# A change to a kernel

A Trainium2 kernel in Tile. Each change is traced through the code before it is run; then its result is given, and at the end why.

## The inputs

The reference program's inputs, by name, type and shape:

~~~text
x: float32 [4, 1024, 512]
ctx_768: float32 [4, 1024, 384]
L0_xattn_Wq: float32 [512, 1024]
L0_xattn_Wk: float32 [384, 1024]
L0_xattn_Wv: float32 [384, 1024]
L0_xattn_Wo: float32 [1024, 512]
L0_xattn_bo: float32 [512]
L0_xattn_gamma: float32 [512]
L0_xattn_beta: float32 [512]
L1_xattn_norm_w: float32 [512]
L1_xattn_wq: float32 [512, 512]
L1_xattn_wkv: float32 [384, 1024]
L1_xattn_wout: float32 [512, 512]
~~~

## The kernel

This version passes the check below. Lines that stand in the diff are not repeated here, as marked.

~~~python
# ... lines 1 to 4 stand in the diff
from concourse import mybir
from concourse._compat import with_exitstack
from concourse.masks import make_identity
F32 = mybir.dt.float32
F32R = mybir.dt.float32r
AF = mybir.ActivationFunctionType
ALU = mybir.AluOpType
AX = mybir.AxisListType
P = 128
S = 1024
NT = S // P
DQ = 512
NQ = DQ // P
DC = 384
NC_ = DC // P
H = 16
HD0 = 64
INNER = H * HD0
NPAIR = INNER // P
HD1 = 32
NGRP = DQ // P
# ... lines 26 to 31 stand in the diff
    nc = tc.nc
    x, c = a["x"], a["ctx_768"]
    B = x.shape[0]
# ... lines 35 to 46 stand in the diff
    nc.gpsimd.memset(ones, 1.0)
    nhalf = const.tile([P, 16], F32, name="nhalf")
    nc.gpsimd.memset(nhalf, -0.5)
    cols = const.tile([P, 3, NQ], F32, name="cols")
    for i, n in enumerate(("gamma", "beta", "norm_w")):
        nc.scalar.dma_start(cols[:, i, :], a[n])
    bo = const.tile([P, DQ], F32, name="bo")
    nc.scalar.dma_start(bo, a["bo"].partition_broadcast(P))
    cos = const.tile([P, NT, HD1], F32, name="cos")
    nc.scalar.dma_start(cos, a["cos"])
    sin = const.tile([P, NT, HD1], F32, name="sin")
    nc.scalar.dma_start(sin, a["sin"])
    def move(o, i):
        nc.sync.dma_start(o.bitcast(F32), i.bitcast(F32))
    def rsqrt(o, v):
        nc.gpsimd.tensor_tensor(o, v, nhalf[:, : v.shape[1]], ALU.pow)
    def split(hi, lo, src):
# ... lines 64 to 74 stand in the diff
                nc.sync.dma_start(raw[:, : n * P].rearrange("p (n m) -> p n m", n=n), src)
            else:
                n = 4
                nc.sync.dma_start(raw, a[name][i * P : (i + 1) * P, j * 512 : (j + 1) * 512])
            split(w[:, 0, : n * P], w[:, 1, : n * P], raw[:, : n * P])
            kept[key] = dram.tile([P, 2, n * P], F32R, name=f"d_{key}")
            move(kept[key], w[:, :, : n * P])
# ... lines 82 to 192 stand in the diff
                nc.vector.bn_aggr(mv[:, t, :], st)
            nc.vector.tensor_scalar(ve, mv[:, :, 1], 1.0, EPS, ALU.mult, ALU.add)
            rsqrt(rs, ve)
# ... lines 196 to 391 stand in the diff
    emb = np.concatenate([freqs, freqs], axis=-1)
    cos, sin = np.cos(emb).astype(np.float32), np.sin(emb).astype(np.float32)
    sin[:, : HD1 // 2] *= -1
    return [np.ascontiguousarray(v.reshape(NT, P, HD1).transpose(1, 0, 2)) for v in (cos, sin)]
def kernel(**inputs):
    import concourse.bacc as bacc
    from concourse.bass_utils import run_bass_kernel_spmd as run
    def by_feature(v):
        return np.ascontiguousarray(np.asarray(v).reshape(NQ, P).T)
    L0, L1 = "L0_xattn_", "L1_xattn_"
    given = {n: np.ascontiguousarray(inputs[n]) for n in ("x", "ctx_768")}
    given |= {n: np.ascontiguousarray(inputs[L0 + n]) for n in ("Wq", "Wk", "Wv", "Wo", "bo")}
    given |= {n: by_feature(inputs[L0 + n]) for n in ("gamma", "beta")}
    given |= {n: np.ascontiguousarray(inputs[L1 + n]) for n in ("wq", "wkv", "wout")}
    given["norm_w"] = by_feature(inputs[L1 + "norm_w"])
    given["cos"], given["sin"] = _rope_tables()
    nc = bacc.Bacc("TRN2", target_bir_lowering=False, num_devices=1)
    arrays = {f"in_{n}_dram": v for n, v in given.items()}
    aps = {n: nc.dram_tensor(f"in_{n}_dram", v.shape, F32, kind="ExternalInput").ap() for n, v in given.items()}
    out = nc.dram_tensor("out_0_dram", given["x"].shape, F32, kind="ExternalOutput").ap()
    with tile.TileContext(nc, schedule_with_timeline_sim=True) as tc:
        xattn_kernel(tc, aps, out)
    r = run(nc, [arrays], core_ids=[0])
    return r.results[0]["out_0_dram"]
~~~

## The check

Each version is built for the chip and then run in the instruction-level simulator with its race detector on. The run must end, and the outputs must be finite and agree with the reference within bounds. A version can fail by a data race, a semaphore race, a deadlock, NaN or inf, wrong values, a read of memory that it has not written, or a refusal by the build. The simulator fills memory that was never written with NaN and refuses most reads of bytes that still belong to an earlier tile. Tile gives a tile its slot at its first write; tiles of one tag take their slots in the order in which the code first writes them, while other ready work may be reordered; a deadlock over slots is found when the kernel is built. The race detector takes semaphore waits and drains, with what follows from them, as order. Queue order serves between TensorE's matmuls and transposes, except in the row-tile case below; on another engine it does not order a compute instruction's write after an earlier compute instruction's read, whatever the distance. It also counts as data races, when nothing orders them, two engines on one PSUM bank and 32-partition quadrant, reads included; two matmuls from different row tiles of one tiling mode into one bank and quadrant; and two Pool instructions in which different Q7 cores both read or both write the same 16 partitions, the cores being counted from each operand's start partition. A wait on an engine's compute instruction covers its earlier compute instructions. Most reads of SBUF or PSUM bytes last written under another tensor's name are refused, padding included.

## Change 1, to the kernel above

~~~diff
--- before.py
+++ after.py
@@ -1,4 +1,5 @@
 from contextlib import ExitStack
+from itertools import chain
 import numpy as np
 import concourse.bass as bass
 import concourse.tile as tile
@@ -26,6 +27,8 @@
 EPS = 1e-5
 EPS_L2 = 1e-12
 QB = 256
+BUFS = {"stk": 5, "qst": 4, "e4": 8, "wo": 2, "os": 1, "hT": 4, "w": 2, "w3": 3, "raw": 1, "f0": 1, "f1": 2, "p4": 4, "in": 2}
+R0, R1 = (0.5, 0), 1.3
 SCALE1 = float(np.sqrt(np.float32(HD1)))
 @with_exitstack
 def xattn_kernel(ctx: ExitStack, tc: tile.TileContext, a: dict, out: bass.AP):
@@ -35,12 +38,19 @@
     const = ctx.enter_context(tc.tile_pool(name="const", bufs=1))
     sb = ctx.enter_context(tc.tile_pool(name="sb", bufs=2))
     dram = ctx.enter_context(tc.tile_pool(name="dram", bufs=1, space=bass.MemoryType.DRAM))
-    ps_s = ctx.enter_context(tc.tile_pool(name="ps_s", bufs=2, space=bass.MemoryType.PSUM))
-    ps_1 = ctx.enter_context(tc.tile_pool(name="ps_1", bufs=4, space=bass.MemoryType.PSUM))
-    def bank(name):
-        return ps_1.tile([P, 512], F32, tag="bank", name=name)
-    def t2(name, dt=F32):
-        return sb.tile([P, 512], dt, tag="t2", bufs=12, name=name)
+    psum = ctx.enter_context(tc.tile_pool(name="psum", bufs=2, space=bass.MemoryType.PSUM))
+    halves = []
+    def bank(name, tag):
+        if tag == "s":
+            if not halves:
+                two = psum.tile([P, 2, 512], F32, tag=tag, name=name)
+                halves.extend((two[:, 1, :], two[:, 0, :]))
+            return halves.pop()
+        return psum.tile([P, 512], F32, tag=tag, bufs={"pe": 3, "acc": 1}[tag], name=name)
+    def pair_(name, tag, dt=F32):
+        return sb.tile([P, 2, 512], dt, tag=tag, bufs=BUFS[tag], name=name)
+    def one(name, tag):
+        return sb.tile([P, 512], F32, tag=tag, bufs=BUFS[tag], name=name)
     ident = const.tile([P, P], F32, name="ident")
     make_identity(nc, ident)
     ones = const.tile([P, HD0], F32, name="ones")
@@ -64,11 +74,11 @@
         nc.scalar.copy(hi, src)
         nc.vector.tensor_sub(lo, src, hi)
     kept = {}
-    def weight(b, name, i, j=0):
+    def weight(b, name, i, tag, j=0):
         key = f"{name}_{i}_{j}"
-        w = sb.tile([P, 2, 512], F32R, tag="w", bufs=5, name=f"w_{key}_{b}")
+        w = pair_(f"w_{key}_{b}", tag, F32R)
         if key not in kept:
-            raw = t2(f"raw_{key}")
+            raw = one(f"raw_{key}", "raw")
             if name in ("Wq", "Wk"):
                 n = NQ if name == "Wq" else NC_
                 src = a[name][:, i * P : (i + 1) * P].rearrange("(n p) m -> p n m", p=P)
@@ -82,111 +92,55 @@
         else:
             move(w[:, :, : kept[key].shape[2]], kept[key])
         return w
-    def product(pp, terms, first=True, last=True):
+    def product(pp, terms):
         n = len(terms)
         for i, (lh, ll, rh, rl) in enumerate(terms):
-            nc.tensor.matmul(pp, lh, rh, start=first and i == 0, stop=False)
+            nc.tensor.matmul(pp, lh, rh, start=i == 0, stop=False)
             nc.tensor.matmul(pp, lh, rl, start=False, stop=False)
-            nc.tensor.matmul(pp, ll, rh, start=False, stop=last and i == n - 1)
-    def rotated(b, t, pp, dst, name):
+            nc.tensor.matmul(pp, ll, rh, start=False, stop=i == n - 1)
+    def by_columns(w, m, rhs, n):
+        s = [slice(k * m, (k + 1) * m) for k in range(n)]
+        return [(w[:, 0, s[k]], w[:, 1, s[k]], *rhs[k]) for k in range(n)]
+    def rotated(b, t, pp, dst, name, tag, acc):
         hd = HD1 // 2
         def heads(ap):
             return ap.rearrange("p (h d) -> p h d", d=HD1)
         def spread(ap):
             return ap.to_broadcast([P, H, ap.shape[2]])
         c_, s_ = cos[:, t : t + 1, :], sin[:, t : t + 1, :]
-        u = t2(f"{name}_u")
-        w = t2(f"{name}_w")
+        uw = pair_(f"{name}_uw", tag)
+        u, w = uw[:, 0, :], uw[:, 1, :]
         nc.vector.tensor_mul(heads(u), heads(pp), spread(c_))
         nc.vector.tensor_mul(heads(w)[:, :, :hd], heads(pp)[:, :, hd:], spread(s_[:, :, :hd]))
         nc.vector.tensor_mul(heads(w)[:, :, hd:], heads(pp)[:, :, :hd], spread(s_[:, :, hd:]))
         nc.gpsimd.tensor_add(u, u, w)
         nc.scalar.activation(w, u, AF.Square)
-        ss = sb.tile([P, H], F32, tag="ss", bufs=2, name=f"{name}_s")
+        ss = sb.tile([P, H], F32, tag="ss", bufs=4, name=f"{name}_s")
         nc.vector.tensor_reduce(ss, heads(w), AX.X, ALU.add)
-        sm = sb.tile([P, H], F32, tag="sm", bufs=2, name=f"{name}_m")
+        sm = sb.tile([P, H], F32, tag="sm", bufs=4, name=f"{name}_m")
         nc.vector.tensor_scalar_max(sm, ss, EPS_L2 * EPS_L2)
-        ri = sb.tile([P, H], F32, tag="ri", bufs=2, name=f"{name}_r")
+        ri = sb.tile([P, H], F32, tag="ri", bufs=4, name=f"{name}_r")
         rsqrt(ri, sm)
         nc.vector.tensor_mul(heads(w), heads(u), ri.unsqueeze(2).to_broadcast([P, H, HD1]))
-        pt = bank(f"{name}_t")
-        for g in range(NGRP):
-            nc.tensor.transpose(pt[:, g * P : (g + 1) * P], w[:, g * P : (g + 1) * P], ident)
-        hi, lo = t2(f"{name}_hi", F32R), t2(f"{name}_lo", F32R)
-        split(hi, lo, pt)
-        for i, v in enumerate((hi, lo)):
-            move(
-                dst[i, :, :, t * P : (t + 1) * P].rearrange("g p s -> p g s"),
-                v.rearrange("p (g s) -> p g s", g=NGRP),
-            )
-    def context_side(b):
-        kd = [dram.tile([2, P, S], F32R, name=f"k0_{b}_{p}") for p in range(NPAIR)]
-        vd = dram.tile([NPAIR, P, NT, P], F32, name=f"v0_{b}")
-        kd1 = dram.tile([2, NGRP, P, S], F32R, name=f"k1_{b}")
-        vd1 = dram.tile([NGRP, P, NT, P], F32, name=f"v1_{b}")
-        ct = []
-        for h in range(2):
-            raw = []
-            for t in range(4):
-                raw.append(t2(f"c_{b}_{h}_{t}"))
-                r0 = (4 * h + t) * P
-                nc.sync.dma_start(raw[t][:, :DC], c[b, r0 : r0 + P, :])
-            hi = sb.tile([P, NC_, 512], F32R, tag="ctx", bufs=4, name=f"ch_{b}_{h}")
-            lo = sb.tile([P, NC_, 512], F32R, tag="ctx", bufs=4, name=f"cl_{b}_{h}")
-            for k in range(NC_):
-                pp = bank(f"ptc_{b}_{h}_{k}")
-                for t in range(4):
-                    nc.tensor.transpose(pp[:, t * P : (t + 1) * P], raw[t][:, k * P : (k + 1) * P], ident)
-                split(hi[:, k, :], lo[:, k, :], pp)
-            ct.append((hi, lo))
-        for p in range(NPAIR):
-            w = weight(b, "Wk", p)
-            for h in range(2):
-                pp = bank(f"pk_{b}_{p}_{h}")
-                product(
-                    pp,
-                    [
-                        (w[:, 0, k * P : (k + 1) * P], w[:, 1, k * P : (k + 1) * P], ct[h][0][:, k, :], ct[h][1][:, k, :])
-                        for k in range(NC_)
-                    ],
+        def rest():
+            pt = bank(f"{name}_t", acc)
+            for g in range(NGRP):
+                nc.tensor.transpose(pt[:, g * P : (g + 1) * P], w[:, g * P : (g + 1) * P], ident)
+            hl = pair_(f"{name}_hl", tag, F32R)
+            split(hl[:, 0, :], hl[:, 1, :], pt)
+            for i in range(2):
+                move(
+                    dst[i, :, :, t * P : (t + 1) * P].rearrange("g p s -> p g s"),
+                    hl[:, i, :].rearrange("p (g s) -> p g s", g=NGRP),
                 )
-                for i, v in enumerate(nat(pp, f"k0_{b}_{p}_{h}")):
-                    move(kd[p][i, :, h * 512 : (h + 1) * 512], v)
-        def tokens(name, j, finish):
-            w = [weight(b, name, k, j) for k in range(NC_)]
-            for t in range(NT):
-                pp = bank(f"p{name}_{b}_{j}_{t}")
-                s = slice((t % 4) * P, (t % 4 + 1) * P)
-                product(
-                    pp,
-                    [
-                        (ct[t // 4][0][:, k, s], ct[t // 4][1][:, k, s], w[k][:, 0, :], w[k][:, 1, :])
-                        for k in range(NC_)
-                    ],
-                )
-                finish(t, pp)
-        def keep_v(dst, name):
-            def finish(t, pp):
-                v = t2(f"{name}_{t}")
-                nc.any.tensor_copy(v, pp)
-                nc.sync.dma_start(dst[:, :, t, :].rearrange("n p f -> p n f"), v.rearrange("p (n f) -> p n f", f=P))
-            return finish
-        for j in range(2):
-            tokens("Wv", j, keep_v(vd[4 * j : 4 * j + 4], f"v0_{b}_{j}"))
-        tokens("wkv", 0, lambda t, pp: rotated(b, t, pp, kd1, f"k1_{b}_{t}"))
-        tokens("wkv", 1, keep_v(vd1, f"v1_{b}"))
-        return kd, vd, kd1, vd1
-    def nat(pp, name):
-        hi, lo = t2(f"{name}_hi", F32R), t2(f"{name}_lo", F32R)
-        split(hi, lo, pp)
-        return hi, lo
-    def norm_T(b, h, layer, xt):
+        return rest
+    def norm_T(b, h, layer, xt, tag, hTtag, acc):
         n = f"{layer}_{b}_{h}"
-        rs = sb.tile([P, 4], F32, tag="rs", bufs=2, name=f"rs{n}")
-        ve = sb.tile([P, 4], F32, tag="ve", bufs=2, name=f"ve{n}")
-        xh = [t2(f"xh{n}_{t}") for t in range(4)]
+        rs = sb.tile([P, 4], F32, tag=f"rs{layer}", bufs=2, name=f"rs{n}")
+        ve = sb.tile([P, 4], F32, tag=f"ve{layer}", bufs=2, name=f"ve{n}")
+        mv = sb.tile([P, 4, 2], F32, tag=f"mv{layer}", bufs=2, name=f"mv{n}")
         if layer == 0:
-            mv = sb.tile([P, 4, 2], F32, tag="mv", bufs=2, name=f"mv{n}")
+            xh = xt
             for t in range(4):
                 st = sb.tile([P, 6], F32, tag="st", bufs=2, name=f"st{n}_{t}")
                 nc.vector.bn_stats(st, xt[t])
@@ -196,196 +150,333 @@
             for t in range(4):
                 nc.vector.tensor_scalar(xh[t], xt[t], mv[:, t, 0:1], rs[:, t : t + 1], ALU.subtract, ALU.mult)
         else:
-            ss = sb.tile([P, 4], F32, tag="mv", bufs=2, name=f"mv{n}")
+            xp = [pair_(f"xh{n}_{t}", tag) for t in range(2)]
+            xh = [xp[t // 2][:, t % 2, :] for t in range(4)]
             for t in range(4):
-                nc.scalar.activation(xh[t], xt[t], AF.Square, accum_out=ss[:, t : t + 1])
-            nc.vector.tensor_scalar(ve, ss, 1.0 / DQ, EPS, ALU.mult, ALU.add)
+                nc.scalar.activation(xh[t], xt[t], AF.Square, accum_out=mv[:, t, 0:1])
+            nc.vector.tensor_scalar(ve, mv[:, :, 0], 1.0 / DQ, EPS, ALU.mult, ALU.add)
             rsqrt(rs, ve)
             for t in range(4):
                 nc.vector.tensor_scalar_mul(xh[t], xt[t], rs[:, t : t + 1])
-        res = []
-        for k in range(NQ):
-            pp = bank(f"pth{n}_{k}")
-            for t in range(4):
-                nc.tensor.transpose(pp[:, t * P : (t + 1) * P], xh[t][:, k * P : (k + 1) * P], ident)
-            full = t2(f"hf{n}_{k}")
-            if layer == 0:
-                nc.vector.tensor_scalar(full, pp, cols[:, 0, k : k + 1], cols[:, 1, k : k + 1], ALU.mult, ALU.add)
-            else:
-                nc.vector.tensor_scalar_mul(full, pp, cols[:, 2, k : k + 1])
-            hT = sb.tile([P, 2, 512], F32R, tag="hT", bufs=5, name=f"hT{n}_{k}")
-            split(hT[:, 0, :], hT[:, 1, :], full)
-            res.append(hT)
-        return res
-    def query_side0(b):
-        qd = [dram.tile([2, P, S], F32R, name=f"q0_{b}_{p}") for p in range(NPAIR)]
+        def rest(res):
+            for k in range(NQ):
+                pp = bank(f"pth{n}_{k}", acc)
+                for t in range(4):
+                    nc.tensor.transpose(pp[:, t * P : (t + 1) * P], xh[t][:, k * P : (k + 1) * P], ident)
+                hT = pair_(f"hT{n}_{k}", hTtag, F32R)
+                full = one(f"hf{n}_{k}", f"f{layer}")
+                if layer == 0:
+                    nc.vector.tensor_scalar(full, pp, cols[:, 0, k : k + 1], cols[:, 1, k : k + 1], ALU.mult, ALU.add)
+                else:
+                    nc.vector.tensor_scalar_mul(full, pp, cols[:, 2, k : k + 1])
+                split(hT[:, 0, :], hT[:, 1, :], full)
+                res.append((hT[:, 0, :], hT[:, 1, :]))
+        return rest
+    class Given:
+        def __init__(g, b):
+            g.layer0 = False
+            g.q0 = [dram.tile([2, P, S], F32R, name=f"q0_{b}_{p}") for p in range(NPAIR)]
+            g.k0 = [dram.tile([2, P, S], F32R, name=f"k0_{b}_{p}") for p in range(NPAIR)]
+            g.v0 = dram.tile([P, NT, INNER], F32, name=f"v0_{b}")
+            g.k1 = dram.tile([2, NGRP, P, S], F32R, name=f"k1_{b}")
+            g.v1 = dram.tile([P, NT, DQ], F32, name=f"v1_{b}")
+    def given(b, g):
+        def keep(pp, dst, h, name):
+            hl = pair_(name, "p4", F32R)
+            split(hl[:, 0, :], hl[:, 1, :], pp)
+            move(dst[:, :, h * 512 : (h + 1) * 512].rearrange("i p s -> p i s"), hl)
+        def load(src, h, width, name):
+            tiles = [pair_(f"{name}_{b}_{h}_{t}", "in") for t in range(2)]
+            for t in range(2):
+                r0 = (4 * h + 2 * t) * P
+                nc.sync.dma_start(tiles[t][:, :, :width], src[b, r0 : r0 + 2 * P, :].rearrange("(t p) d -> p t d", p=P))
+            return [tiles[t // 2][:, t % 2, :] for t in range(4)]
+        ct = []
+        raw = [load(c, h, DC, "c") for h in range(2)]
+        yield
         for h in range(2):
-            xt = [t2(f"x0_{b}_{h}_{t}") for t in range(4)]
-            for t in range(4):
-                r0 = (4 * h + t) * P
-                nc.sync.dma_start(xt[t], x[b, r0 : r0 + P, :])
-            hT = norm_T(b, h, 0, xt)
+            hi = sb.tile([P, NC_, 512], F32R, tag="ctx", bufs=4, name=f"ch_{b}_{h}")
+            lo = sb.tile([P, NC_, 512], F32R, tag="ctx", bufs=4, name=f"cl_{b}_{h}")
+            for k in range(NC_):
+                pp = bank(f"ptc_{b}_{h}_{k}", "pe")
+                for t in range(4):
+                    nc.tensor.transpose(pp[:, t * P : (t + 1) * P], raw[h][t][:, k * P : (k + 1) * P], ident)
+                split(hi[:, k, :], lo[:, k, :], pp)
+            ct.append([(hi[:, k, :], lo[:, k, :]) for k in range(NC_)])
+            yield
+        hT = [[], []]
+        def norm(h):
+            later = norm_T(b, h, 0, load(x, h, DQ, "x0"), None, "hT", "pe")
+            yield
+            later(hT[h])
+            yield
+        def K():
             for p in range(NPAIR):
-                w = weight(b, "Wq", p)
-                pp = bank(f"pq_{b}_{p}_{h}")
-                product(
-                    pp,
-                    [
-                        (w[:, 0, k * P : (k + 1) * P], w[:, 1, k * P : (k + 1) * P], hT[k][:, 0, :], hT[k][:, 1, :])
-                        for k in range(NQ)
-                    ],
-                )
-                for i, v in enumerate(nat(pp, f"q0_{b}_{p}_{h}")):
-                    move(qd[p][i, :, h * 512 : (h + 1) * 512], v)
-        return qd
-    def stack0(src, order, name):
-        s = sb.tile([P, 2, S], F32R, tag="stk", bufs=5, name=name)
+                w = weight(b, "Wk", p, "w")
+                for h in range(2):
+                    pp = bank(f"pk_{b}_{p}_{h}", "pe")
+                    product(pp, by_columns(w, P, ct[h], NC_))
+                    keep(pp, g.k0[p], h, f"k0_{b}_{p}_{h}")
+                    yield
+        def Q(h):
+            for p in range(NPAIR):
+                w = weight(b, "Wq", p, "w")
+                pp = bank(f"pq_{b}_{p}_{h}", "pe")
+                product(pp, by_columns(w, P, hT[h], NQ))
+                keep(pp, g.q0[p], h, f"q0_{b}_{p}_{h}")
+                yield
+        def tokens(name, j, finish):
+            w = [weight(b, name, k, "w3", j) for k in range(NC_)]
+            for t in range(NT):
+                pp = bank(f"p{name}_{b}_{j}_{t}", "pe")
+                s = slice((t % 4) * P, (t % 4 + 1) * P)
+                c_ = ct[t // 4]
+                product(pp, [(c_[k][0][:, s], c_[k][1][:, s], w[k][:, 0, :], w[k][:, 1, :]) for k in range(NC_)])
+                yield from finish(t, pp)
+        def keep_v(dst, name):
+            two = [None]
+            def finish(t, pp):
+                if t % 2 == 0:
+                    two[0] = pair_(f"{name}_{t}", "p4")
+                nc.any.tensor_copy(two[0][:, t % 2, :], pp)
+                if t % 2 == 1:
+                    nc.sync.dma_start(dst[:, t - 1 : t + 1, :], two[0])
+                yield
+            return finish
+        def V(j):
+            return tokens("Wv", j, keep_v(g.v0[:, :, j * 512 : (j + 1) * 512], f"v0_{b}_{j}"))
+        def K1():
+            rest = []
+            def finish(t, pp):
+                rest.append(rotated(b, t, pp, g.k1, f"k1_{b}_{t}", "p4", "pe"))
+                yield
+                if t:
+                    rest[t - 1]()
+            yield from tokens("wkv", 0, finish)
+            yield
+            rest[-1]()
+        V1 = tokens("wkv", 1, keep_v(g.v1, f"v1_{b}"))
+        n0, n1 = norm(0), norm(1)
+        k0 = K()
+        run(n0, 1)
+        for i in range(16):
+            if i == 6:
+                run(n0, 1)
+                yield
+                run(n1, 1)
+            run(k0, 1)
+            yield
+        if b == 0:
+            yield from turns(Q(0), V(0))
+            run(n1, 1)
+            yield from turns(Q(1), V(1))
+            g.layer0 = True
+            yield from K1()
+            yield from V1
+        else:
+            yield from turns(Q(0), K1())
+            yield from V(0)
+            run(n1, 1)
+            yield from turns(Q(1), chain(V(1), V1))
+            g.layer0 = True
+    def stack0(src, heads, tok, order, name, tag):
+        s = sb.tile([P, len(heads), tok.stop - tok.start], F32R, tag=tag, bufs=BUFS[tag], name=name)
+        r = slice(heads[0] * HD0, (heads[-1] + 1) * HD0)
         for i, part in enumerate(order):
-            move(s[i * HD0 : (i + 1) * HD0], src[part].rearrange("(j d) s -> d j s", d=HD0))
+            move(s[i * HD0 : (i + 1) * HD0], src[part, r, tok].rearrange("(j d) s -> d j s", d=HD0))
         return s
-    def attend0(b, qd, kd, vd):
-        xt = []
+    def attend0(b, g, xt):
         for t in range(NT):
             xt.append(sb.tile([P, DQ], F32, tag="x", bufs=8, name=f"x_{b}_{t}"))
             nc.sync.dma_start(xt[t], x[b, t * P : (t + 1) * P, :])
             nc.gpsimd.tensor_add(xt[t], xt[t], bo)
         for p in range(NPAIR):
-            pair0(b, p, qd[p], kd[p], vd[p], xt)
-        return xt
-    def pair0(b, p, qd, kd, vd, xt):
+            yield from pair0(b, p, g, xt)
+    def pair0(b, p, g, xt):
         n = f"{b}_{p}"
-        qs = stack0(qd, (0, 1), f"qs_{n}")
-        ks = [stack0(kd, (0, 1), f"ks_{n}"), stack0(kd, (1, 0), f"kx_{n}")]
+        ks = [stack0(g.k0[p], (j,), slice(0, S), (0, 1), f"ks_{n}_{j}", "stk") for j in range(2)]
         v = sb.tile([P, NT, P], F32, tag="v", bufs=2, name=f"v_{n}")
-        nc.sync.dma_start(v, vd)
-        wo = weight(b, "Wo", p)
+        nc.sync.dma_start(v, g.v0[:, :, p * P : (p + 1) * P])
+        wo = weight(b, "Wo", p, "wo")
         r = [slice(j * HD0, (j + 1) * HD0) for j in range(2)]
         for qb in range(S // QB):
-            eT = [sb.tile([P, NT, QB], F32, tag="wide", bufs=4, name=f"eT_{n}_{qb}_{j}") for j in range(2)]
-            rT = bank(f"rT_{n}_{qb}")
+            if qb % 2 == 0:
+                tok = slice(qb * QB, (qb + 2) * QB)
+                qs = [stack0(g.q0[p], (0, 1), tok, (o, 1 - o), f"q{o}_{n}_{qb}", "qst") for o in range(2)]
+            eT = [
+                [sb.tile([P, 4, QB], F32, tag="e4", bufs=BUFS["e4"], name=f"eT_{n}_{qb}_{j}_{g_}") for g_ in range(2)]
+                for j in range(2)
+            ]
+            rT = None
             for i in range(QB // P):
-                q0 = qb * QB + i * P
+                q0 = (qb % 2) * QB + i * P
                 rb = sb.tile([P, P], F32, tag="rb", bufs=2, name=f"rb_{n}_{qb}_{i}")
+                li = sb.tile([P, 2], F32, tag="li", bufs=4, name=f"li_{n}_{qb}_{i}")
                 for j in range(2):
-                    sc = ps_s.tile([P, S], F32, tag="s", name=f"s0_{n}_{qb}_{i}_{j}")
+                    sc = psum.tile([P, S], F32, tag="s", name=f"s0_{n}_{qb}_{i}_{j}")
                     for o in range(2):
                         for kb in range(2):
                             nc.tensor.matmul(
                                 sc[:, kb * 512 : (kb + 1) * 512],
-                                qs[:, j, q0 : q0 + P],
-                                ks[o][:, j, kb * 512 : (kb + 1) * 512],
+                                qs[o][:, j, q0 : q0 + P],
+                                ks[j][:, 0, kb * 512 : (kb + 1) * 512],
                                 start=o == 0,
                                 stop=o == 1,
                             )
                     m = sb.tile([P, 1], F32, tag="m", bufs=4, name=f"m_{n}_{qb}_{i}_{j}")
                     nc.vector.tensor_reduce(m, sc, AX.X, ALU.max, negate=True)
-                    e = sb.tile([P, S], F32, tag="e", bufs=3, name=f"e0_{n}_{qb}_{i}_{j}")
+                    e = sb.tile([P, S], F32, tag="e4", bufs=BUFS["e4"], name=f"e0_{n}_{qb}_{i}_{j}")
                     l = sb.tile([P, 1], F32, tag="l", bufs=4, name=f"l_{n}_{qb}_{i}_{j}")
                     nc.scalar.activation(e, sc, AF.Exp, bias=m, accum_out=l)
-                    li = sb.tile([P, 1], F32, tag="li", bufs=4, name=f"li_{n}_{qb}_{i}_{j}")
-                    nc.vector.reciprocal(li, l)
-                    nc.gpsimd.tensor_scalar(rb[:, r[j]], ones, li, HD0**-0.5, ALU.mult, ALU.mult)
-                    for g in range(2):
-                        pp = bank(f"pe_{n}_{qb}_{i}_{j}_{g}")
+                    nc.vector.reciprocal(li[:, j : j + 1], l)
+                    nc.gpsimd.tensor_scalar(rb[:, r[j]], ones, li[:, j : j + 1], HD0**-0.5, ALU.mult, ALU.mult)
+                    for g_ in range(2):
+                        pp = bank(f"pe_{n}_{qb}_{i}_{j}_{g_}", "pe")
                         for k in range(4):
                             nc.tensor.transpose(
-                                pp[:, k * P : (k + 1) * P], e[:, (4 * g + k) * P : (4 * g + k + 1) * P], ident
+                                pp[:, k * P : (k + 1) * P], e[:, (4 * g_ + k) * P : (4 * g_ + k + 1) * P], ident
                             )
-                        to = eT[j][:, 4 * g : 4 * g + 4, i * P : (i + 1) * P]
+                        to = eT[j][g_][:, :, i * P : (i + 1) * P]
                         of = pp.rearrange("p (k q) -> p k q", q=P)
-                        if g == 0:
+                        if g_ == 0:
                             nc.vector.tensor_copy(to, of)
                         else:
                             nc.scalar.copy(to, of)
-                nc.tensor.transpose(rT[:, i * P : (i + 1) * P], rb, ident)
-            rs = t2(f"rTs_{n}_{qb}")
-            nc.scalar.copy(rs[:, :QB], rT[:, :QB])
-            av = bank(f"av_{n}_{qb}")
+                rT = rT if i else bank(f"rT_{n}_{qb}", "pe")
+                nc.tensor.transpose(
+                    rT[:, i * P : (i + 1) * P], rb, ident
+                )
+            vals = one(f"vals_{n}_{qb}", "f1")[:, :QB]
+            nc.scalar.copy(vals, rT[:, :QB])
+            av = bank(f"av_{n}_{qb}", "acc")
             for k in range(NT):
                 for j in range(2):
-                    nc.tensor.matmul(av[r[j], :QB], v[:, k, r[j]], eT[j][:, k, :], start=k == 0, stop=k == NT - 1)
-            vals = t2(f"vals_{n}_{qb}")
-            nc.vector.tensor_mul(vals[:, :QB], av[:, :QB], rs[:, :QB])
+                    nc.tensor.matmul(
+                        av[r[j], :QB], v[:, k, r[j]], eT[j][k // 4][:, k % 4, :], start=k == 0, stop=k == NT - 1
+                    )
+            nc.vector.tensor_mul(vals, av[:, :QB], vals)
             vs = sb.tile([P, 2, QB], F32R, tag="vs", bufs=2, name=f"vs_{n}_{qb}")
-            split(vs[:, 0, :], vs[:, 1, :], vals[:, :QB])
+            split(vs[:, 0, :], vs[:, 1, :], vals)
             add_projection(vs, wo, xt[qb * 2 : qb * 2 + 2], f"po0_{n}_{qb}")
-    def add_projection(vs, w, xt, name):
-        for i, x_ in enumerate(xt):
-            pp = bank(f"{name}_{i}")
+            yield
+    def add_projection(vs, w, xt, name, tag="acc", first=0):
+        for i, x_ in enumerate(xt, first):
+            pp = bank(f"{name}_{i}", tag)
             s = slice(i * P, (i + 1) * P)
             product(pp, [(vs[:, 0, s], vs[:, 1, s], w[:, 0, :], w[:, 1, :])])
             nc.vector.tensor_add(x_, x_, pp)
-    def query_side1(b, xt):
-        qd = dram.tile([2, NGRP, P, S], F32R, name=f"q1_{b}")
+    def turns(*steps):
+        steps = list(steps)
+        while steps:
+            for s in list(steps):
+                if next(s, "end") == "end":
+                    steps.remove(s)
+                else:
+                    yield
+    def query1(b, xt, qd):
+        w = [weight(b, "wq", k, "e4") for k in range(NQ)]
+        rest = []
         for h in range(2):
-            hT = norm_T(b, h, 1, xt[4 * h : 4 * h + 4])
-            w = [weight(b, "wq", k) for k in range(NQ)]
+            hT = []
+            later = norm_T(b, h, 1, xt[4 * h : 4 * h + 4], "qst", "e4", "s")
+            yield
+            later(hT)
+            yield
             for t in range(4):
-                pp = bank(f"pq1_{b}_{h}_{t}")
+                pp = bank(f"pq1_{b}_{h}_{t}", "s")
                 s = slice(t * P, (t + 1) * P)
-                product(pp, [(hT[k][:, 0, s], hT[k][:, 1, s], w[k][:, 0, :], w[k][:, 1, :]) for k in range(NQ)])
-                rotated(b, 4 * h + t, pp, qd, f"q1_{b}_{h}_{t}")
-        return qd
-    def stack1(src, g, heads, tok, is_k, name):
-        s = sb.tile([P, len(heads), tok.stop - tok.start], F32R, tag="stk", bufs=5, name=name)
+                product(pp, [(hT[k][0][:, s], hT[k][1][:, s], w[k][:, 0, :], w[k][:, 1, :]) for k in range(NQ)])
+                rest.append(rotated(b, 4 * h + t, pp, qd, f"q1_{b}_{h}_{t}", "qst", "s"))
+                yield
+                if len(rest) > 1:
+                    rest.pop(0)()
+        yield
+        rest.pop(0)()
+    def stack1(src, g, heads, tok, is_k, name, tag):
+        s = sb.tile([P, len(heads), tok.stop - tok.start], F32R, tag=tag, bufs=BUFS[tag], name=name)
+        r = slice(heads[0] * HD1, (heads[-1] + 1) * HD1)
         for i in range(4):
             part = i // 2 if is_k else i % 2
-            r = slice(heads[0] * HD1, (heads[-1] + 1) * HD1)
-            move(
-                s[i * HD1 : (i + 1) * HD1], src[part, g, r, tok].rearrange("(j d) s -> d j s", d=HD1)
-            )
+            move(s[i * HD1 : (i + 1) * HD1], src[part, g, r, tok].rearrange("(j d) s -> d j s", d=HD1))
         return s
     def attend1(b, qd, kd, vd, xt):
+        last = None
         for g in range(NGRP):
             n = f"{b}_{g}"
-            ks = [stack1(kd, g, (2 * u, 2 * u + 1), slice(0, S), True, f"k1s_{n}_{u}") for u in range(2)]
+            ks = [stack1(kd, g, (j,), slice(0, S), True, f"k1s_{n}_{j}", "stk") for j in range(4)]
             v = sb.tile([P, NT, P], F32, tag="v", bufs=2, name=f"v1_{n}")
-            nc.sync.dma_start(v, vd[g])
-            wo = weight(b, "wout", g)
+            nc.sync.dma_start(v, vd[:, :, g * P : (g + 1) * P])
+            wo = weight(b, "wout", g, "wo")
             for qb in range(2):
-                qs = stack1(qd, g, (0, 1, 2, 3), slice(qb * 512, (qb + 1) * 512), False, f"q1s_{n}_{qb}")
-                av = bank(f"av1_{n}_{qb}")
-                es = sb.tile([P, 4, 512], F32, tag="wide", bufs=4, name=f"es_{n}_{qb}")
+                tok = slice(qb * 512, (qb + 1) * 512)
+                qs = [stack1(qd, g, (2 * u, 2 * u + 1), tok, False, f"q1s_{n}_{qb}_{u}", "qst") for u in range(2)]
+                av = bank(f"av1_{n}_{qb}", "acc")
+                es = [pair_(f"es_{n}_{qb}_{u}", "e4") for u in range(2)]
                 for k in range(NT):
-                    e = es if k == 0 else sb.tile([P, 4, 512], F32, tag="wide", bufs=4, name=f"e1_{n}_{qb}_{k}")
                     for u in range(2):
-                        sc = ps_s.tile([P, 2, 512], F32, tag="s", name=f"s1_{n}_{qb}_{k}_{u}")
+                        e = es[u] if k == 0 else pair_(f"e1_{n}_{qb}_{k}_{u}", "e4")
+                        sc = psum.tile([P, 2, 512], F32, tag="s", name=f"s1_{n}_{qb}_{k}_{u}")
                         for j in range(2):
-                            nc.tensor.matmul(
-                                sc[:, j, :],
-                                ks[u][:, j, k * P : (k + 1) * P],
-                                qs[:, 2 * u + j, :],
-                                start=True,
-                                stop=True,
-                            )
-                        nc.scalar.activation(e[:, 2 * u : 2 * u + 2, :], sc, AF.Exp, scale=SCALE1)
-                    for j in range(4):
-                        r = slice(j * HD1, (j + 1) * HD1)
-                        nc.tensor.matmul(av[r, :], v[:, k, r], e[:, j, :], start=k == 0, stop=k == NT - 1)
-                    if k:
-                        nc.vector.tensor_add(es, es, e)
-                sums = bank(f"l1_{n}_{qb}")
-                for j in range(4):
-                    nc.tensor.matmul(
-                        sums[j * HD1 : (j + 1) * HD1, :], ones[:, :HD1], es[:, j, :], start=True, stop=True
-                    )
-                rc = t2(f"rc_{n}_{qb}")
-                nc.vector.reciprocal(rc, sums)
-                o = t2(f"o_{n}_{qb}")
-                nc.vector.tensor_mul(o, av, rc)
-                vs = sb.tile([P, 2, 512], F32R, tag="hT", bufs=5, name=f"os_{n}_{qb}")
-                split(vs[:, 0, :], vs[:, 1, :], o)
-                add_projection(vs, wo, xt[qb * 4 : qb * 4 + 4], f"po1_{n}_{qb}")
+                            kj = ks[2 * u + j][:, 0, k * P : (k + 1) * P]
+                            nc.tensor.matmul(sc[:, j, :], kj, qs[u][:, j, :], start=True, stop=True)
+                        nc.scalar.activation(e, sc, AF.Exp, scale=SCALE1)
+                        for j in range(2):
+                            r = slice((2 * u + j) * HD1, (2 * u + j + 1) * HD1)
+                            nc.tensor.matmul(av[r, :], v[:, k, r], e[:, j, :], start=k == 0, stop=k == NT - 1)
+                        if k:
+                            nc.vector.tensor_add(es[u], es[u], e)
+                    if last and next(last, "end") == "end":
+                        last = None
+                    yield
+                last = finish1(n, qb, es, av, wo, xt)
+        for _ in last:
+            yield
         for t in range(NT):
             nc.sync.dma_start(out[b, t * P : (t + 1) * P, :], xt[t])
-    ahead = (*context_side(0), query_side0(0))
-    for b in range(B):
-        kd, vd, kd1, vd1, qd = ahead
-        xt = attend0(b, qd, kd, vd)
-        qd1 = query_side1(b, xt)
-        if b + 1 < B:
-            ahead = (*context_side(b + 1), query_side0(b + 1))
-        attend1(b, qd1, kd1, vd1, xt)
+    def finish1(n, qb, es, av, wo, xt):
+        o = one(f"o_{n}_{qb}", "f1")
+        nc.scalar.copy(o, av)
+        yield
+        sums = bank(f"l1_{n}_{qb}", "pe")
+        for j in range(4):
+            nc.tensor.matmul(
+                sums[j * HD1 : (j + 1) * HD1, :], ones[:, :HD1], es[j // 2][:, j % 2, :], start=True, stop=True
+            )
+        rc = one(f"rc_{n}_{qb}", "f1")
+        nc.vector.reciprocal(rc, sums)
+        nc.vector.tensor_mul(o, o, rc)
+        vs = pair_(f"os_{n}_{qb}", "os", F32R)
+        split(vs[:, 0, :], vs[:, 1, :], o)
+        yield
+        yield
+        for i in range(2):
+            add_projection(vs, wo, xt[qb * 4 + 2 * i : qb * 4 + 2 * i + 2], f"po1_{n}_{qb}", "pe", 2 * i)
+            yield
+    def run(steps, n):
+        for _ in range(n):
+            next(steps, None)
+    def layer1(b, g, xt):
+        qd = dram.tile([2, NGRP, P, S], F32R, name=f"q1_{b}")
+        yield from query1(b, xt, qd)
+        yield from attend1(b, qd, g.k1, g.v1, xt)
+    def both(main, side, ratio):
+        due = 0.0
+        for _ in main:
+            due += ratio
+            while due >= 1:
+                due -= 1
+                next(side, None)
+    batches = [Given(b) for b in range(B)]
+    todo = [given(b, g) for b, g in enumerate(batches)]
+    while not batches[0].layer0:
+        next(todo[0])
+    for b, g in enumerate(batches):
+        xt = []
+        nxt = todo[b + 1] if b + 1 < B else iter(())
+        both(attend0(b, g, xt), chain(todo[b], nxt), R0[b > 0])
+        for _ in todo[b]:
+            pass
+        both(layer1(b, g, xt), nxt, R1)
 def _rope_tables():
     inv_freq = 1.0 / 10000.0 ** (np.arange(0, HD1, 2, dtype=np.float32) / HD1)
     freqs = np.einsum("i,j->ij", np.arange(S, dtype=np.float32), inv_freq)
~~~

### Trace

1. Hunks in order.
 - Import of `chain`; new `BUFS`, `R0`, `R1`.
 - PSUM pools merge into `psum`: tags "s" (2), "pe" (3), "acc" (1). `halves` splits an "s" tile. `pair_`/`one` replace `t2`.
 - `weight` takes a tag; `by_columns` is added; `rotated` returns a deferred `rest`.
 - `norm_T` defers its transposes; layer 0 normalises in place.
 - `Given`/`given` replace `context_side`/`query_side0`, with new layouts for v0 and v1.
 - `stack0` and `stack1` change tiles, and `attend0`, `pair0`, `query1`, `attend1` become generators; `finish1`, `run`, `both` are added.

2. PSUM. "s" is [P,1024] fp32, two banks, twice: 4. "pe" 3, "acc" 1. The total is 8 banks, exactly what exists.

3. SBUF, bytes per partition, 32-byte padding.
 - Large tags: stk 20480, qst 16384, e4 32768, wo 8192, os 4096, hT 16384, w 8192, w3 12288, raw 2048, f0 2048, f1 4096, p4 16384, in 8192, ctx 24576, x 16384, v 8192, rb 1024, vs 4096. Sum 205824.
 - const: 512+256+64+64+2048+1024+1024 = 4992.
 - Small: ss, sm, ri 256 each; rs, ve, mv at two layers 384; st 64; m, l, li 384. Sum 1600.
 - Total 212416. The Trainium skill's SBUF page gives 224 KiB less a 16 KiB DMA scratch, about 208 KiB (about 212,800), so about 400 bytes remain.
 - The old code's large tags also sum to 205824 (t2 24576, w 20480, stk 40960, wide 32768, e 12288, ctx 24576, hT 20480, v, x, vs, rb), so growth is only the small tags' 576. It fits, narrowly.

4. Is everything `attend0(1)` reads emitted before it? The loop runs `both(attend0(...), ..., R0[b > 0])` with ratio 0 for b=1, and drains `todo[b]` only afterwards. So `layer1(0)` must have finished `given(1)`.
 - `given(1)` yields: 1 after the loads, 2 in the h loop, 16+1 in the K loop, 8+9 in `turns(Q(0), K1())`, 8 in V(0), 8+16 in the last turns. Sum 69.
 - `layer1(0)` yields: `query1` 2×6+1 = 13, `attend1` 4·2·8 = 64, and the last `finish1` 5. Sum 82, times 1.3 gives 106 side steps.
 - 106 exceeds 70, so q0, k0, v0, k1 and v1 are all written first. Later batches see the same count.

5. Batch 0. `while not batches[0].layer0` runs through Q(1) and V(1), and the same `next` enters K1 to its first yield. Remaining yields: K1 8, V1 8. `attend0(0)` yields 32, times 0.5 gives 16. K1's last `rest[-1]()` runs on the way, and `for _ in todo[b]` ends the generator before `layer1`. k1 and v1 are written.

6. Slots in `halves`. `query1` takes per batch 8 pth, 8 pq1 and 8 pt banks: 24, even, so the list is empty before `attend1` asks for "s" tiles itself. The h=0 part takes 4+7 = 11, so one tile holds (pt2, pth'0). Each half's reads are emitted before the next `bank` call, so no tile waits for one two tiles later. Each half is [P,512] fp32, one bank.

7. Does the single "acc" slot deadlock in `attend1`? The new av is first written at k=0, u=0, before `next(last)` emits `nc.scalar.copy(o, av)` of the old one.
 - The new matmul must await that copy. The copy needs the old av's last matmul and an f1 slot, and earlier f1 users are complete in code. It needs nothing of the new av.
 - In strict code order there would be a loop: av u0 blocks PE, exp u1 waits for its scores, and the copy follows exp u1 on ACT. But a matmul without a slot is held while ready work goes ahead: the u=1 scores, exp u1, then the copy. No dependency cycle exists.

8. e4, eight slots.
 - In `attend1`, old es 2, new es 2, e 2 at k=1: 6 until `sums` is emitted.
 - In `query1`, 4 wq and 4 hT; the second half's hT follow the first half's products.
 - In `pair0`, 4 eT and 4 e; the next e finds the first e read already.

9. qst, four slots: before xp'0 only uw3 is still open, then xp'0 and xp'1 make three; uw4 and hl3 come after those are read. p4, four slots: under `turns(Q(0), K1())`, uw_{t-1}, uw_t, Q's hl and hl_{t-1} are at most four, and Q's hl is already moved out.

10. "in", two slots: `raw = [load(c, h, DC, "c") for h in range(2)]` writes four tiles before any is read. c_1 waits for the h=0 transposes, which need only c_0, `ident`, "pe" and "ctx". The x0_1 load follows `later(hT[0])`. "hT" has 4; the h=1 tiles come after Q(0). "w" and "w3" are each reused by one generator at a time.

11. "pe", three slots shared by both streams: rT stays open while i=1 takes four other banks, leaving two to rotate; its second transpose needs `rb`, not those banks. No "pe" tile is open over a yield: `rotated` reads pp before it yields, and `sums` is read by the reciprocal at once.

12. Other lifetimes. wo: `finish1` of the last qb uses group g's wo while g+1's is loaded, two in all. os: 1, with `finish1` ending in 6 of the next 8 steps. stk: 5, and the old ks are read before the next group's first write. x: the tiles are stored by the out DMA before the next batch.

13. Values. `stack0` gives ks as (hi, lo) and qs as (hi, lo) and (lo, hi); the two matmuls sum all four products. `stack1` stacks hi, hi, lo, lo against hi, lo, hi, lo. `g.v0[:, :, p*P...]` holds token t·128+partition, as `keep_v` writes `dst[:, t - 1 : t + 1, :]`. `add_projection` with `first` 2 slices vs columns 256..511 for xt 2 and 3. Layer 1 reads `mv[:, :, 0]`, whose four entries `accum_out` wrote.

14. Operand rules. `tensor_mul(vals, av, vals)` and `tensor_mul(o, o, rc)` take at most one PSUM input, as the PSUM page requires for VectorE. GpSimd touches `u`, `w`, `rb` and xt only, all SBUF. In `split`, the VectorE read of pt needs hi, so it follows the ScalarE read of that bank. The av groups lie in different quadrants.

15. Weighing. No fault was found. The riskiest accesses are `attend0(1)`'s reads of k0, q0 and v0, closed by `both(layer1(b, g, xt), nxt, R1)` with 106 steps against 69; next come the about 400 spare bytes and the reordering that the av copy needs. The forecast is a pass.

Verdict before the run: it passes the check (chance of passing: 82 in 100).

### Result

The version passed the check.

## Why change 1 passed

A near version produced NaN or inf:

~~~text
NonfiniteError: v0_0_101 has 131072 nan elements, 100%
~~~

From that version to this one:

~~~diff
--- before.py
+++ after.py
@@ -29,5 +29,5 @@
 QB = 256
 BUFS = {"stk": 5, "qst": 4, "e4": 8, "wo": 2, "os": 1, "hT": 4, "w": 2, "w3": 3, "raw": 1, "f0": 1, "f1": 2, "p4": 4, "in": 2}
-START, R0, R1 = 36, (0.8, 0), 1.3
+R0, R1 = (0.5, 0), 1.3
 SCALE1 = float(np.sqrt(np.float32(HD1)))
 @with_exitstack
@@ -175,4 +175,5 @@
     class Given:
         def __init__(g, b):
+            g.layer0 = False
             g.q0 = [dram.tile([2, P, S], F32R, name=f"q0_{b}_{p}") for p in range(NPAIR)]
             g.k0 = [dram.tile([2, P, S], F32R, name=f"k0_{b}_{p}") for p in range(NPAIR)]
@@ -266,8 +267,17 @@
             run(k0, 1)
             yield
-        yield from turns(Q(0), K1())
-        yield from V(0)
-        run(n1, 1)
-        yield from turns(Q(1), chain(V(1), V1))
+        if b == 0:
+            yield from turns(Q(0), V(0))
+            run(n1, 1)
+            yield from turns(Q(1), V(1))
+            g.layer0 = True
+            yield from K1()
+            yield from V1
+        else:
+            yield from turns(Q(0), K1())
+            yield from V(0)
+            run(n1, 1)
+            yield from turns(Q(1), chain(V(1), V1))
+            g.layer0 = True
     def stack0(src, heads, tok, order, name, tag):
         s = sb.tile([P, len(heads), tok.stop - tok.start], F32R, tag=tag, bufs=BUFS[tag], name=name)
@@ -445,7 +455,5 @@
     def run(steps, n):
         for _ in range(n):
-            if next(steps, "end") == "end":
-                return False
-        return True
+            next(steps, None)
     def layer1(b, g, xt):
         qd = dram.tile([2, NGRP, P, S], F32R, name=f"q1_{b}")
@@ -461,10 +469,12 @@
     batches = [Given(b) for b in range(B)]
     todo = [given(b, g) for b, g in enumerate(batches)]
-    run(todo[0], START)
+    while not batches[0].layer0:
+        next(todo[0])
     for b, g in enumerate(batches):
         xt = []
         nxt = todo[b + 1] if b + 1 < B else iter(())
         both(attend0(b, g, xt), chain(todo[b], nxt), R0[b > 0])
-        run(todo[b], 1000)
+        for _ in todo[b]:
+            pass
         both(layer1(b, g, xt), nxt, R1)
 def _rope_tables():
~~~

The tightest place is batch 0's start of `attend0(0, ...)`. `pair0` emits `nc.sync.dma_start(v, g.v0[:, :, p * P : (p + 1) * P])` before its first yield, and `both` takes no side step before that yield. So `V(0)`, which writes the columns of pairs 0 to 3, must already have been emitted, and `V(1)` must be before pair 4 starts: Tile tracks dependencies through the accesses traced so far, and a read traced before its write waits for nothing. That rule comes from the Tile description, and the NaN fill of unwritten memory from the check's statement.

`while not batches[0].layer0: next(todo[0])` keeps it right, because `g.layer0 = True` stands after both `turns` calls, hence after Q(1) and V(1).

The near version used `run(todo[0], START)` with 36. Its steps were 1 + 2 + 17 = 20 yields, then 16 of the 17 in `turns(Q(0), K1())`; V(0) had not begun. Pair 0's whole slice was unwritten. The message fits: 131072 = 128 × 8 × 128, one pair's slice of the DRAM tile `v0_0`, and 100% is NaN. That the suffixed name means this tile is likely; the message does not name the reader.

For batch 1, 82 main steps at 1.3 give 106 side steps against 69 yields.

On a chip. No chip run of this version is shown, and a pass in the simulator leaves that open.

The trace in hindsight. The forecast was right. Step 5 decided it, with "runs through Q(1) and V(1)"; step 4's 69, 82 and 106 recount correctly for the next batch. Step 3's total of 212416 bytes also recounts.

Step 14 is false in "GpSimd touches `u`, `w`, `rb` and xt only": `rsqrt` also runs there on `rs`, `ve`, `ri`, `sm` and `nhalf`, and `ones`, `li` and `bo` are operands too. All are SBUF, so its conclusion stands.

Step 15 named `attend0(1)`'s reads as riskiest; the near run broke in batch 0's, which step 5 closes. Step 7 leaned on the scheduler's reordering; the pass settles that the build found no deadlock, and step 3's narrow space.

To carry over. When producers and consumers become interleaved generators, count the producer steps emitted before each consumer's first read, for the first batch as well as the steady ones, since Tile orders a read only after writes already traced.
